# A change to a kernel

A Trainium2 kernel in Tile. Each change is traced through the code before it is run; then its result is given, and at the end why.

## The inputs

The reference program's inputs, by name, type and shape:

~~~text
x: float32 [16, 192, 64, 64]
L0_conv_m0: float32 [192, 3, 1]
L0_conv_m1: float32 [192, 3, 3]
L0_conv_m2: float32 [192, 3, 3]
L0_conv_m3: float32 [192, 1, 3]
L0_conv_b0: float32 [192, 3, 1]
L0_conv_b1: float32 [192, 3, 1]
L0_conv_b2: float32 [192, 3, 1]
L0_conv_b3: float32 [192, 1, 1]
L0_conv_f0: float32 [192, 3, 1]
L0_conv_f1: float32 [192, 3, 1]
L0_conv_f2: float32 [192, 3, 1]
L1_conv_W: float32 [192, 960]
L1_conv_b: float32 [192]
L2_conv_x_proj_weight: float32 [4, 38, 192]
L2_conv_dt_projs_weight: float32 [4, 192, 6]
L2_conv_dt_projs_bias: float32 [4, 192]
L2_conv_A_logs: float32 [768, 16]
L2_conv_Ds: float32 [768]
L3_conv_w3: float32 [192, 1, 3, 3]
L3_conv_w5: float32 [192, 1, 5, 5]
L3_conv_wh: float32 [192, 1, 1, 7]
L3_conv_wv: float32 [192, 1, 7, 1]
L3_conv_pw: float32 [192, 192]
L3_conv_gamma: float32 [192]
L3_conv_beta: float32 [192]
~~~

## The kernel

This version passes the check below. Parts that the changes do not touch are left out, as marked.

~~~python
from contextlib import ExitStack
import numpy as np
import concourse.bass as bass
import concourse.tile as tile
from concourse import mybir
from concourse.bass import ds
from concourse.masks import make_identity
from concourse._compat import with_exitstack
F32 = mybir.dt.float32
BF16 = mybir.dt.bfloat16
AF = mybir.ActivationFunctionType
ALU = mybir.AluOpType
AX = mybir.AxisListType
PSUM = bass.MemoryType.PSUM
DRAM = bass.MemoryType.DRAM
P = 128
C = 192
NT = 3
HW = 64
L = HW * HW
BLOCKS = [(0, 0), (1, 0), (0, 1), (1, 1), (2, 1), (1, 2), (2, 2)]
INTO = [[(n, ji) for n, (ji, jo) in enumerate(BLOCKS) if jo == j] for j in range(NT)]
NG = 6
GR = 96
K, N, R = 4, 16, 6
LC = 1024
NC_ = L // LC
ORDER = (1, 3, 0, 2)
RD = 2 * R
# ... lines 30 to 44 left out
class _Engines:
    def __init__(self, tc, in_order):
        nc = tc.nc
        of = (lambda e: _InOrder(tc, e)) if in_order else (lambda e: e)
        self.pe, self.act, self.dve = of(nc.tensor), of(nc.scalar), of(nc.vector)
        self.gps, self.sp = of(nc.gpsimd), of(nc.sync)
# ... lines 51 to 53 left out
    def later(self, call):
        if self.in_order:
            self._later.append(call)
# ... lines 57 to 66 left out
TANH = "exp_and_others"
SOFTPLUS = "softplus"
SIGMOID = "sigmoid_and_others"
@with_exitstack
def conv_preact_kernel(ctx: ExitStack, tc: tile.TileContext, a: dict):
    nc = tc.nc
    x_in = a["x"]
    out = a["out"]
    npair = x_in.shape[0]
    def row_tiles(ap):
        return ap.rearrange("(j p) l -> p j l", p=P)
    dram = ctx.enter_context(tc.tile_pool(name="dram", bufs=1, space=DRAM))
    x1_d = dram.tile([NT * P, L], F32, name="x1_d")
    S = HW + 6
    x3_d = dram.tile([npair, NT, P, S, S], F32, name="x3_d")
    y0_d = dram.tile([npair, P, L], F32, name="y0_d")
    z_d = dram.tile([npair, NT * P, L], F32, name="z_d")
    zstat_d = dram.tile([npair, P, NT * 2], F32, name="zstat_d")
# ... lines 85 to 90 stand in the diff
    BP = 96
    pick = const.tile([BP, 2 * N], BF16, name="pick")
    pick_mix = const.tile([BP, N, 2, 64], BF16, name="pick_mix")
    for part in range(3):
        rows = slice(32 * part, 32 * part + 32)
        nc.vector.tensor_copy(pick[rows, :], ident[rows, rows])
    for half in range(2):
        nc.vector.tensor_copy(
            pick_mix[:, :, half, :],
            pick[:, N * half : N * half + N].unsqueeze(2).to_broadcast([BP, N, 64]),
        )
    def load(name, shape, pool=const):
        t = pool.tile(shape, F32, name="t_" + name, tag="t_" + name)
        nc.sync.dma_start(out=t, in_=a[name])
        return t
    grp = load("grp", [P, len(BLOCKS), P])
    dtw = const.tile([32 + RD, K, NT, P], F32, name="t_dtw")
    for r in (0, 32):
        nc.sync.dma_start(out=dtw[r : r + RD], in_=a["dtw"])
    dtb = load("dtb", [P, K, NT])
    a_neg = load("alog", [P, K, NT, N])
    dsk = load("dsk", [P, K, NT])
    b1c = load("b1c", [P, NT])
# ... lines 114 to 131 left out
    nc.vector.tensor_tensor(dsk[:, 0, :], dsk[:, 0, :], dsk[:, 1, :], ALU.add)
    nc.vector.tensor_tensor(dsk[:, 2, :], dsk[:, 2, :], dsk[:, 3, :], ALU.add)
    nc.vector.tensor_tensor(dsk[:, 0, :], dsk[:, 0, :], dsk[:, 2, :], ALU.add)
    def exp_and_ln():
        tc.keep_in_program_order(nc.scalar.preload_act_table_set("natural_log_exp_and_others"))
    def softplus(o, v, pool, shape, bias=0.0):
        rows = shape[0]
        e = pool.tile([P] + shape[1:], F32, name="sp_e", tag="sp_e")[:rows]
        w1 = pool.tile([P] + shape[1:], F32, name="sp_w", tag="sp_w")[:rows]
        ln = pool.tile([P] + shape[1:], F32, name="sp_l", tag="sp_l")[:rows]
        nc.scalar.activation(e, v, AF.Abs, bias=bias)
        nc.scalar.activation(o, v, AF.Relu, bias=bias)
        nc.scalar.activation(e, e, AF.Exp, scale=-1.0)
        nc.scalar.activation(ln, e, AF.Ln, bias=1.0)
        nc.vector.tensor_scalar(w1, e, 1.0, -1.0, ALU.add, ALU.add)
        nc.gpsimd.tensor_tensor(e, e, w1, ALU.subtract)
        nc.gpsimd.tensor_tensor(ln, ln, e, ALU.add)
        nc.gpsimd.tensor_tensor(o, o, ln, ALU.add)
# ... lines 150 to 153 left out
    def input_stats(i, E, pool, bufs, ahead, rest):
        got = {}
        def load(u):
            if u < 8 * NT:
                j, c = divmod(u, 8)
                got[u] = pool.tile([P, 512], F32, name="f0x", tag="f0x", bufs=bufs)
                E.sp.dma_start(out=got[u], in_=row_tiles(x_in[i])[:, j, 512 * c : 512 * c + 512])
        for u in range(ahead):
            load(u)
        for u in range(8 * NT):
            for _ in range(rest):
                yield "l0"
            def stats(x=got.pop(u), j=u // 8, c=u % 8):
# ... lines 167 to 170 left out
    with tc.tile_pool(name="prep", bufs=1) as prep, tc.tile_pool(
        name="prep_ps", bufs=2, space=PSUM
    ) as pps, tc.tile_pool(name="f0", bufs=1) as f0:
        m12 = load("m12", [GR, 2, NG, GR], prep)
        m3 = load("m3", [GR, NG, 32], prep)
        mask12 = load("mask12", [GR, GR], prep)
        m0r = load("m0r", [GR, NG], prep)
        b012 = load("b012", [GR, 3, NG], prep)
        b3c = load("b3c", [P, NT], prep)
        f012 = load("f012", [GR, 3, NG], prep)
        w12 = prep.tile([GR, 2, NG, GR], F32, name="w12")
        w3 = prep.tile([GR, NG, 32], F32, name="w3")
        softplus(w12, m12, prep, [GR, 2, NG, GR])
        softplus(w3, m3, prep, [GR, NG, 32])
        softplus(sp0, m0r, prep, [GR, NG])
        nc.vector.tensor_tensor(
            w12.rearrange("p i g m -> p (i g) m"),
            w12.rearrange("p i g m -> p (i g) m"),
            mask12.unsqueeze(1).to_broadcast([GR, 2 * NG, GR]),
            ALU.mult,
        )
        nc.vector.tensor_tensor(
            w3, w3, mask12[:, 0:32].unsqueeze(1).to_broadcast([GR, NG, 32]), ALU.mult
        )
        nc.scalar.activation(tf, f012, AF.Tanh)
        for s, off in ((0, -0.5), (1, 0.5)):
            nc.vector.scalar_tensor_tensor(
                bias0[:, :, s], sp0, off, b012[:, 0, :], ALU.mult, ALU.add
            )
        for i, (src, dst) in enumerate(((bias0, bias1), (bias1, bias2))):
            for g in range(NG):
                pb = pps.tile([GR, 2], F32, name="pb", tag="pb")
                nc.tensor.matmul(pb, w12[:, i, g, :], src[:, g, :], start=True, stop=True)
                nc.vector.tensor_scalar(
                    dst[:, g, :], pb, b012[:, i + 1, g : g + 1], None, ALU.add
                )
        for j in range(NT):
# ... lines 208 to 213 left out
            nc.vector.tensor_scalar(bias3[:, j, :], pb3, b3c[:, j : j + 1], None, ALU.add)
        l0m = load("l0m", [P, NT, 24], prep)
        l0f = load("l0f", [P, NT, 9], prep)
        softplus(soft_r, l0m, prep, [P, NT, 24])
        nc.scalar.activation(tanh_r, l0f, AF.Tanh)
        m1_r = soft_r[:, :, 3:12].rearrange("p j (i k) -> p j i k", k=3)
        part = prep.tile([P, NT, 9], F32, name="l0p")
        part_v = part.rearrange("p j (i k) -> p j i k", k=3)
        def over_first(o, v):
            nc.vector.tensor_tensor(
                part_v, m1_r, v.unsqueeze(2).to_broadcast([P, NT, 3, 3]), ALU.mult
            )
            nc.vector.tensor_reduce(o, part_v, AX.X, ALU.add)
        nc.vector.tensor_tensor(
            mix_r.rearrange("p j (i k) -> p j i k", k=3),
            m1_r,
            tanh_r[:, :, 0:3].unsqueeze(2).to_broadcast([P, NT, 3, 3]),
# ... lines 231 to 233 left out
        for s, off in ((0, -0.5), (1, 0.5)):
            nc.vector.scalar_tensor_tensor(
                bias0_r[:, :, s, :], soft_r[:, :, 0:3], off, bias_r[:, :, 0:3], ALU.mult, ALU.add
            )
            over_first(bias1_r[:, :, s, :], bias0_r[:, :, s, :])
            nc.vector.tensor_tensor(
                bias1_r[:, :, s, :], bias1_r[:, :, s, :], bias_r[:, :, 3:6], ALU.add
            )
        wm = prep.tile([P, NG, P + GR], F32, name="wm")
        wt = prep.tile([GR, NG, 2 * P], F32, name="wt")
        nc.vector.memset(wt[:, :, P : P + GR], 0.0)
        def product(name, m, n, left_t, right):
            o = prep.tile([P, P], F32, name=name, tag=name, bufs=2)[:m, :n]
# ... lines 247 to 251 left out
        for g in range(NG):
            for _ in range(4):
                next(early)
            w1, w2 = w12[:, 0, g, :], w12[:, 1, g, :]
            w1_t = product("w1_t", GR, GR, w1, ident[:GR, :GR])
            w2_t = product("w2_t", GR, GR, w2, ident[:GR, :GR])
            into = prep.tile([GR, P], F32, name="into", tag="into", bufs=2)
            nc.vector.tensor_scalar(into[:, :GR], ident[:GR, :GR], tf[:, 0, g : g + 1], None, ALU.mult)
# ... lines 260 to 265 left out
            for o, n, m in ((0, GR, w1), (GR, GR, w12_), (2 * GR, 32, w123)):
# ... lines 267 to 269 left out
        for _ in early:
            pass
        nc.sync.dma_start(out=wm_d, in_=wm)
        nc.sync.dma_start(out=wt_d, in_=wt)
        w3x3 = load("w3x3", [P, NT, 3, 3], prep)
        w5x5 = load("w5x5", [P, NT, 5, 5], prep)
        w1x7 = load("w1x7", [P, NT, 7], prep)
        w7x1 = load("w7x1", [P, NT, 7], prep)
        nc.vector.memset(wc, 0.0)
        nc.vector.tensor_copy(wc[:, :, 1:6, 1:6], w5x5)
        for part, w in (
            (wc[:, :, 2:5, 2:5], w3x3),
            (wc[:, :, 3, :], w1x7),
            (wc[:, :, :, 3], w7x1),
        ):
            nc.vector.tensor_tensor(part, part, w, ALU.add)
        for j in range(NT):
            diag = prep.tile([P, AHEAD_PE, P], F32, name="diag", tag="diag", bufs=1)
            many = PE_TAPS if j else AHEAD_PE
            for t, (ty, tx) in enumerate(TAPS[:many]):
                nc.gpsimd.tensor_scalar(
# ... lines 291 to 296 stand in the diff
                return dram.tile(shape, dtype, name=f"{name}{n}")
            self.x2 = d("x2_d", [NT * P, L])
            self.b = d("b_d", [P, L])
            self.c = d("c_d", [P, L])
            self.dt = d("dt_d", [K * RD, L])
            self.bp = d("bp_d", [K, BP, L], BF16)
            self.cp = d("cp_d", [2 * 2 * N, L])
            self.dtp = d("dtp_d", [2 * RD, L])
            self.gm = const.tile([P, NT], F32, name=f"gm{n}")
            self.rstd = const.tile([P, NT], F32, name=f"rstd{n}")
            self.std = const.tile([P, NT], F32, name=f"std{n}")
    sets = [Made(n) for n in range(2)]
    x_gm = [const.tile([P, NT], F32, name=f"x_gm{n}") for n in range(2)]
    x_rstd = [const.tile([P, NT], F32, name=f"x_rstd{n}") for n in range(2)]
    over = ctx.enter_context(tc.tile_pool(name="over", bufs=1))
    X = over.tile([P, S, S], F32, name="X")
    Xt = over.tile([P, L], F32, name="Xt")
    zst = over.tile([P, NT, 8, 6], F32, name="zst")
    zmv = over.tile([P, NT, 2], F32, name="zmv")
    inside = slice(3, 3 + HW)
    nc.gpsimd.memset(X, 0.0)
    def rows_of(at, n):
        return X[:, 3 + at // HW : 3 + (at + n) // HW, inside]
    def image(ap):
        return ap.rearrange("p (h w) -> p h w", w=HW)
    def columns(ap):
        return ap.rearrange("p (h w) -> p w h", w=HW)
    def normalise(eng, o, v, gm, rstd, j):
        eng.tensor_scalar(o, v, gm[:, j : j + 1], rstd[:, j : j + 1], ALU.subtract, ALU.mult)
    def on_scalar(E, o, v, less, rstd, j):
        E.act.activation(o, v, AF.Identity, bias=less[:, j : j + 1])
        E.act.activation(o, o, AF.Copy, scale=rstd[:, j : j + 1])
    class Banks:
        def __init__(self, pool, many):
            self._pool, self._turn, self._many = pool, 0, many
        def __call__(self, name, which=None):
            if which is None:
                which = self._turn = (self._turn + 1) % self._many
            return self._pool.tile([P, 512], F32, name=name, tag=f"ps{which}")
    def group_norm(E, st, stat, ps, gm, rstd, tiles=range(NT), aside=None, std=None):
        m = len(tiles)
        mv = stat.tile([P, NT, 2], F32, name="mv", tag="mv")
        mean = stat.tile([P, NT], F32, name="mean", tag="mean")
        d2 = stat.tile([P, NT], F32, name="d2", tag="d2")
        half = stat.tile([P, NT], F32, name="half", tag="half")
        aside = E.in_order if aside is None else aside
        small = E.gps if aside else E.dve
        small.memset(half, -0.5)
        for j in tiles:
            E.dve.bn_aggr(mv[:, j, :], st[:, j, :, :].rearrange("p c s -> p (c s)"))
        mean, d2, half, mv = mean[:, :m], d2[:, :m], half[:, :m], mv[:, :m, :]
        gm, rstd = gm[:, :m], rstd[:, :m]
        if aside:
            E.act.copy(mean, mv[:, :, 0])
        else:
            E.dve.tensor_copy(mean, mv[:, :, 0])
        def mean_of(src):
            s = ps("gn_sum")
            for jo in tiles:
                into = [x for x in INTO[jo] if x[1] in tiles]
                for n, (b, ji) in enumerate(into):
                    E.pe.matmul(
                        s[:, jo : jo + 1],
                        grp[:, b, :],
                        src[:, ji : ji + 1],
# ... lines 362 to 367 left out
        if aside:
            E.act.activation(gm, s, AF.Copy, scale=1.0 / 6.0)
        else:
            E.dve.tensor_scalar(gm, s, 1.0 / 6.0, None, ALU.mult)
        small.tensor_tensor(d2, mean, gm, ALU.subtract)
        small.tensor_tensor(d2, d2, d2, ALU.mult)
        small.tensor_tensor(d2, d2, mv[:, :, 1], ALU.add)
        yield
        s = yield from mean_of(d2)
        if aside:
            E.act.activation(d2, s, AF.Copy, scale=1.0 / 6.0)
            E.gps.tensor_scalar(d2, d2, 1e-5, None, ALU.add)
        else:
            E.dve.tensor_scalar(d2, s, 1.0 / 6.0, 1e-5, ALU.mult, ALU.add)
        E.gps.tensor_tensor(rstd, d2, half, ALU.pow)
        if std is not None:
            E.gps.tensor_tensor(std, d2, rstd, ALU.mult)
    def along(main, side):
        for y in main:
            next(side, None)
            yield y
        yield from side
    def front(i, o, E, ps, deep, closing=None):
        with tc.tile_pool(name="f_st", bufs=1) as stat:
            sts = [stat.tile([P, NT, 8, 6], F32, name=f"fst{n}") for n in range(2)]
            gm1, rstd1 = (stat.tile([P, NT], F32, name=f"f{n}1") for n in ("gm", "rstd"))
            g0, r0 = x_gm[i % 2], x_rstd[i % 2]
            first = lambda: group_norm(E, x_st, stat, ps, g0, r0)
            side = iter(())
            if deep:
                yield from first()
            with tc.tile_pool(name="f0", bufs=1) as pool:
                if not deep:
                    gn = first()
                    if closing is not None:
                        side = closing(E, ps, pool)
                        for _ in range(3):
                            next(side)
                            next(gn, None)
                            yield
                    yield from gn
                yield from along(layer0(i, E, ps, deep, sts[0], g0, r0), side)
            yield from group_norm(E, sts[0], stat, ps, gm1, rstd1)
            yield
            with tc.tile_pool(name="f0", bufs=1) as pool:
                side = input_stats(i + 1, E, pool, 4, 2, 10) if deep else iter(())
                yield from along(layer1(o, E, ps, deep, sts[1], gm1, rstd1), side)
            yield from group_norm(E, sts[1], stat, ps, o.gm, o.rstd, std=o.std)
            yield
            yield from project(o, E, ps)
    def layer0(i, E, ps, deep, st, gm, rstd):
        with tc.tile_pool(name="l0w", bufs=1) as w_, tc.tile_pool(name="l0x", bufs=3) as xk, tc.tile_pool(
            name="l0", bufs=2
        ) as wk, tc.tile_pool(name="l0t", bufs=1) as tk:
            less = w_.tile([P, NT], F32, name="less")
            E.act.activation(less, gm, AF.Copy, scale=-1.0)
            wm = w_.tile([P, NG, P + GR], F32, name="wms")
            wt = w_.tile([GR, NG, 2 * P], F32, name="wts")
# ... lines 426 to 429 left out
            def tail_of(ci, lu, x, sg):
                j, c = divmod(ci, 8)
                E.gps.tensor_tensor(sg, lu[:, 0, :], lu[:, 1, :], ALU.add)
# ... lines 433 to 436 left out
                E.gps.tensor_tensor(lu, lu, sg.unsqueeze(1).to_broadcast([P, 2, 512]), ALU.mult)
# ... lines 438 to 442 left out
                E.act.activation(lu, lu, AF.Sigmoid, scale=-1.0)
                yield
                E.gps.tensor_tensor(sg, lu[:, 1, :], lu[:, 0, :], ALU.subtract)
# ... lines 446 to 450 left out
                E.gps.tensor_scalar(sg, sg, 1e-6, None, ALU.max)
                E.gps.tensor_tensor(x, x, sg, ALU.add)
                for _ in range(3):
                    yield
                E.later(lambda: E.dve.bn_stats(st[:, j, c, :], x))
                E.sp.dma_start(out=row_tiles(x1_d)[:, j, 512 * c : 512 * c + 512], in_=x)
                yield
            def stream(chunks, no):
                xs, xns, m0s, lus, tails = {}, {}, {}, {}, []
                def load(at):
                    if at < len(chunks):
                        ci = chunks[at]
                        j, c = divmod(ci, 8)
                        xs[ci] = xk.tile([P, 512], F32, name="l0_x", tag=f"l0_x{no}")
                        E.sp.dma_start(
                            out=xs[ci], in_=row_tiles(x_in[i])[:, j, 512 * c : 512 * c + 512]
                        )
                def norm(at):
                    if at < len(chunks):
                        ci = chunks[at]
                        xns[ci] = wk.tile([P, 512], F32, name="l0_xn", tag=f"l0_xn{no}")
                        on_scalar(E, xns[ci], xs[ci], less, rstd, ci // 8)
                units = [(ci, q) for ci in chunks for q in range(4)]
                def x_rows(u):
                    if u < len(units):
                        ci, q = units[u]
                        m0s[u] = wk.tile([P, 2, 512], F32, name="m0", tag=f"m0{no}")
                        for r in range(0, P, 32):
                            E.sp.dma_start(
                                out=m0s[u][r : r + 32, :, :],
                                in_=xns[ci][32 * q : 32 * q + 32, :]
                                .unsqueeze(1)
                                .to_broadcast([32, 2, 512]),
                            )
                def tanh(t, p, b, g, s, **kw):
                    E.table(TANH, SIGMOID)
                    E.act.activation(t, p, AF.Tanh, bias=biases[b][:, g, s : s + 1], **kw)
                def add(o, w, v):
                    E.pe.matmul(o, w, v, start=False, stop=True, skip_group_check=True)
                def out(ci, q, p, s):
                    rows = slice(32 * q, 32 * q + 32)
                    o, b = lus[ci][rows, s, :], bias3[rows, ci // 8, s : s + 1]
                    if deep and s:
                        E.dve.tensor_scalar(o, p[last, :], b, None, ALU.add)
                    else:
                        E.act.activation(o, p[last, :], AF.Identity, bias=b)
                def advance():
                    for g in list(tails):
                        if next(g, tails) is tails:
                            tails.remove(g)
                def first(u, s):
                    if u < len(units):
# ... lines 503 to 505 left out
                        tanh(v, v, 0, g, s, scale=sp0[:, g : g + 1])
                def close(before):
                    if before is not None:
                        ci, q, g, ba, t2 = before
                        for s in (1, 0):
                            add(ba[s], wt[:, g, P:], t2[:, s, :])
                            out(ci, q, ba[s], s)
                        if q == 3:
                            sg = tk.tile([P, 512], F32, name="sg", tag=f"sg{no}")
                            tails.append(tail_of(ci, lus.pop(ci), xs.pop(ci), sg))
# ... lines 516 to 518 left out
                norm(0)
# ... lines 520 to 526 left out
                for u, (ci, q) in enumerate(units):
# ... lines 528 to 530 left out
                    m0 = m0s.pop(u)
# ... lines 532 to 537 left out
                    ba = [ps(f"p{s}", 2 * no + s) for s in range(2)]
# ... lines 539 to 544 left out
                    if q == 2 and not late:
                        norm(at + 1)
                    yield "l0"
                    for s in (1, 0):
                        advance()
                        E.pe.matmul(ba[s], wm[:, g, GR:], m0[:, s, :], start=True, stop=True)
                        add(ba[s], wt[:, g, :P], t1[:, s, :])
# ... lines 552 to 555 left out
                        if late and s == 0:
                            norm(at + 1)
                        if q == 3 and s == 0:
                            xns.pop(ci)
# ... lines 560 to 566 left out
            def on_vector(chunks, no):
                bufs = lambda name, shape, n: wk.tile(shape, F32, name=name, tag=f"{name}_{no}", bufs=n)
                xs, xns, lus, tails = {}, {}, {}, []
# ... lines 570 to 574 left out
                def load(at):
                    if at < len(chunks):
                        j, c = divmod(chunks[at], 8)
                        xs[at] = bufs("v_x", [P, 512], 3)
                        E.sp.dma_start(
                            out=xs[at], in_=row_tiles(x_in[i])[:, j, 512 * c : 512 * c + 512]
                        )
                def begin_half(u):
                    if u < len(halves):
                        (ci, s), at = halves[u], u // 2
                        j = ci // 8
                        if s == 0:
                            xns[at] = bufs("v_xn", [P, 512], 2)
                            on_scalar(E, xns[at], xs[at], less, rstd, j)
                        x = xns[at]
# ... lines 590 to 592 left out
                        for k in range(3):
                            E.act.activation(
                                h[:, k, :],
                                x,
                                AF.Identity,
                                bias=bias1_r[:, j, s, k : k + 1],
                                scale=lin_r[:, j, k : k + 1],
                            )
                            E.act.activation(
# ... lines 602 to 604 left out
                                bias=bias0_r[:, j, s, k : k + 1],
                                scale=soft_r[:, j, k : k + 1],
                            )
                def madd(o, v, f, w):
                    E.dve.scalar_tensor_tensor(o, v, f, w, ALU.mult, ALU.add)
                def sum_of(o, vs, at, j, b):
                    f = [soft_r[:, j, at + k : at + k + 1] for k in range(3)]
                    E.dve.tensor_scalar(o, vs[:, 0, :], f[0], bias_r[:, j, b : b + 1], ALU.mult, ALU.add)
                    for k in (1, 2):
                        madd(o, vs[:, k, :], f[k], o)
                def advance():
                    for g in 2 * tails:
                        if g in tails and next(g, tails) is tails:
# ... lines 618 to 623 left out
                for u, (ci, s) in enumerate(halves):
                    j, at = ci // 8, u // 2
                    t, h = ts.pop(u), hs.pop(u)
# ... lines 627 to 662 left out
                    if s == 1:
                        xns.pop(at)
                        tails.append(tail_of(ci, lus.pop(at), xs.pop(at), bufs("v_sg", [P, 512], 1)))
                    advance()
                    yield "l0"
                while tails:
                    yield "l0"
                    advance()
                yield
            mine = VECTOR_CHUNKS if deep else 0
            streams = [stream(list(range(n, 8 * NT - mine, 2)), n) for n in range(2)] if deep else [
                stream(list(range(8 * NT)), 0)
            ]
            if deep:
                streams.append(on_vector(list(range(8 * NT - mine, 8 * NT)), 2))
            while streams:
                kind = None
                for g in list(streams):
                    kind = next(g, streams)
                    if kind is streams:
                        streams.remove(g)
                if streams:
                    yield kind
# ... lines 686 to 730 stand in the diff
                yield
            def advance():
                for g in list(after):
# ... lines 734 to 747 stand in the diff
                        for s, (dy, dx) in enumerate(((0, 0), (0, 1), (0, -1), (1, 0), (-1, 0))):
                            E.pe.matmul(
                                p,
                                w1[:, b, s, :],
                                xps[c][:, ji, 1 + dy : 9 + dy, 1 + dx : 65 + dx],
                                start=(n == 0),
                                stop=(n == last),
# ... lines 755 to 780 stand in the diff
                    for j in range(NT):
                        E.sp.dma_start(
                            out=xns[c][:, j, :],
# ... lines 784 to 797 stand in the diff
                for g in list(after):
                    if next(g, after) is after:
# ... lines 800 to 814 stand in the diff
                            p, proj[:, j, d0 : d0 + m], xns[c][:, j, :], start=(j == 0), stop=(j == NT - 1)
# ... lines 816 to 827 stand in the diff
        with tc.tile_pool(name="sp1", bufs=1) as one, tc.tile_pool(name="sp2", bufs=2) as two:
            nat = one.tile([P, L], F32, name="nat")
            E.sp.dma_start(out=nat[0:64, :], in_=o.b[0:64, :])
            E.sp.dma_start(out=nat[64:128, :], in_=o.c[0:64, :])
            bts, dts = {}, {}
            def load(m):
                if m < NC_:
                    bts[m] = two.tile([P, LC], F32, name="bt")
                    E.sp.dma_start(out=bts[m][64:128, :], in_=o.b[64:128, LC * m : LC * m + LC])
            def load_dt(m):
                if m < NC_:
                    dts[m] = one.tile([2 * RD, LC], F32, name="dtn")
                    E.sp.dma_start(
                        out=dts[m].rearrange("p (h w) -> p h w", w=LC // HW),
                        in_=image(o.dt[: 2 * RD, :])[:, :, 16 * m : 16 * m + 16],
                    )
            small, copy = (E.gps, E.act.copy) if E.in_order else (E.dve, E.dve.tensor_copy)
            load(0)
            load_dt(0)
            for _ in range(5):
                yield "act"
            for m in range(NC_):
                load(m + 1)
                cs = slice(LC * m, LC * m + LC)
                bt = bts.pop(m)
                ct = one.tile([P, LC], F32, name="ct")
                for rows, to in ((slice(0, 64), bt), (slice(64, 128), ct)):
                    (copy if to is ct else E.act.copy)(image(to[rows, :]), columns(nat[rows, :])[:, 16 * m : 16 * m + 16, :])
                    yield "act"
                E.sp.dma_start(out=o.cp[:, cs], in_=ct[64:128, :])
                dt = one.tile([2 * RD, LC], F32, name="dtt")
                copy(image(dt), dts.pop(m).rearrange("p (h w) -> p w h", w=LC // HW))
                for part in range(3):
                    h = one.tile([P, LC], BF16, name="part", tag=f"part{part}")
                    E.act.copy(h, bt)
# ... lines 863 to 868 left out
                    for at, k in enumerate(ORDER):
# ... lines 870 to 875 left out
        sp.dma_start(out=bp, in_=o.bp[k, :, at : at + LC])
        return bp
    def load_dt(sp, o, k, at):
        dt = over.tile([32 + RD, 512], F32, name="dt")
        src, r = (o.dtp, RD * (k // 2)) if k % 2 else (o.dt, RD * (2 + k // 2))
        for h in range(2):
            sp.dma_start(
                out=dt[32 * h : 32 * h + RD, :],
                in_=src[r : r + RD, at + 512 * h : at + 512 * h + 512],
            )
        return dt
    def make_delta(E, v, delta, dt, k, j):
        for h in range(2):
            rows = slice(32 * h, 32 * h + RD)
            E.pe.matmul(
                v[:, 512 * h : 512 * h + 512], dtw[rows, k, j, :], dt[rows, :], start=True, stop=True
            )
        E.table(SOFTPLUS)
        E.act.activation(delta, v, AF.Softplus, bias=dtb[:, k, j : j + 1])
    def load_first(E, o):
        k = ORDER[0]
        xn = over.tile([P, L], F32, name="xn")
        E.sp.dma_start(out=xn, in_=row_tiles(o.x2)[:, 0, :])
        dt = load_dt(E.sp, o, k, 0)
        return xn, load_bp(E.sp, o, k, 0), dt
    def begin(E, o, loaded, psum):
# ... lines 902 to 906 left out
        E.gps.tensor_tensor(image(du), image(delta), columns(xn)[:, : LC // HW, :], ALU.mult)
        return xn, bp, delta, du
    def scans(i, o, p3, st3, begun, nxt, closing):
        E = _Engines(tc, True)
        with ExitStack() as es:
            def pool(name, bufs, **kw):
                return es.enter_context(tc.tile_pool(name=name, bufs=bufs, **kw))
# ... lines 914 to 920 left out
            ps = Banks(pool("l2_ps", 1, space=PSUM), 2)
            todo = []
            for j in range(NT):
                for k in ORDER:
                    for m in range(NC_):
                        todo.append((j, k, (m if k < 2 else NC_ - 1 - m) * LC, m == 0))
            T = len(todo)
            total = T * N
            xns, state, bps, dts, made, ysum = {}, {}, {}, {}, {}, {}
# ... lines 930 to 941 left out
            def load_xn(j):
                if j < NT:
                    xns[j] = over.tile([P, L], F32, name="xn")
                    E.sp.dma_start(out=xns[j], in_=row_tiles(o.x2)[:, j, :])
            less = p3.tile([P, NT], F32, name="less")
            E.act.activation(less, o.gm, AF.Copy, scale=-1.0)
            def norm_xn(j, part, turn):
                if j < NT:
                    v = xns[j][:, LC * part : LC * part + LC]
                    if turn == 0:
                        E.act.activation(v, v, AF.Identity, bias=less[:, j : j + 1])
                    else:
                        E.act.activation(v, v, AF.Copy, scale=o.rstd[:, j : j + 1])
            def load_c(s):
# ... lines 956 to 959 left out
                for b, rows in {
# ... lines 961 to 963 left out
                }[j]:
                    r = row + N * b + n
                    E.sp.dma_start(
                        out=cb[rows, :],
                        in_=src[r : r + 1, at : at + LC].to_broadcast([rows.stop - rows.start, LC]),
                    )
            def step_rest(t):
# ... lines 971 to 973 left out
                make_delta(E, v, delta, dts.pop(t), k, j)
                yield
                du = over.tile([P, LC], F32, name="du", tag="du", bufs=2)
                E.gps.tensor_tensor(image(du), image(delta), seq(xns[j], k, at, LC), ALU.mult)
                made[t] = delta, du
            def decay(s):
# ... lines 980 to 983 left out
                E.act.activation(dA, made[t][0], AF.Exp, scale=a_neg[:, k, j, n : n + 1])
            def spread(s):
# ... lines 986 to 988 left out
                w = [
                    pick[:, n : n + 1].to_broadcast([BP, P]),
                    pick_mix[:, n, :, :].rearrange("p a b -> p (a b)"),
                    pick[:, N + n : N + n + 1].to_broadcast([BP, P]),
# ... lines 993 to 998 left out
            def scan(s):
# ... lines 1000 to 1003 left out
                dA, pbt, cb = dAs.pop(s), pbs.pop(s), cbs.pop(s)
# ... lines 1005 to 1008 left out
                E.dve.tensor_tensor_scan(
                    h[:, flip], dA[:, flip], pbt[:, flip], 0.0 if first else v, ALU.mult, ALU.add
                )
                E.act.copy(v, h[:, 0:1] if back else h[:, LC - 1 : LC])
                E.gps.tensor_tensor(h, h, cb, ALU.mult)
                if n % 4 == 1:
                    E.gps.dma_start(out=h, in_=hs[s - 1], accum_op=ALU.add)
            def add_up(s):
# ... lines 1017 to 1027 left out
                h = hs.pop(s)
                if n % 4 == 1:
                    hs.pop(s - 1)
                if n == 1:
                    ysum[t] = py.tile([P, LC], F32, name="ysum", tag="ysum")
                for c in range(LC // 512):
                    cs = slice(512 * c, 512 * c + 512)
                    E.pe.matmul(
                        ysum[t][:, cs], ident, h[:, cs], start=(n == 1), stop=(n == N - 1)
                    )
                if n == N - 1:
                    if k % 2:
                        E.act.copy(Xt[:, at : at + LC], ysum.pop(t))
                    elif k == 0:
                        E.act.activation(
                            rows_of(at, LC), image(ysum.pop(t)), AF.Identity, bias=o.gm[:, j : j + 1]
                        )
                    else:
                        E.act.copy(rows_of(at, LC), image(ysum.pop(t)))
            def images(t, which, c):
                j, k, at, first = todo[t]
                at += c
                if k == 0:
                    of = [
                        (skip[:, j, :], lambda: xns[j][:, at : at + 512]),
                        (ident, lambda: columns(Xt)[:, at // HW : at // HW + 8, :]),
                    ]
                elif k == 3:
                    of = [(ident, lambda: Xt[:, at : at + 512])]
                elif k == 2:
                    of = [(ident, lambda: rows_of(at, 512))]
# ... lines 1059 to 1061 left out
            def finish(j, c):
# ... lines 1063 to 1066 left out
                r0, r1 = (0 if c == 0 else 3 + 16 * c), (S if c == NC_ - 1 else 19 + 16 * c)
                E.sp.dma_start(out=x3_d[i, j][:, r0:r1, :], in_=X[:, r0:r1, :])
            xns[0], bps[0], *made[0] = begun
# ... lines 1070 to 1077 left out
            E.gps.tensor_tensor(gain, dsk[:, 0, :], o.std, ALU.add)
            for j in range(NT):
                E.act.activation(skip[:, j, :], ident, AF.Copy, scale=gain[:, j : j + 1])
            credit, held = 0, False
            fin = iter(())
            gstep = iter(())
            gm0, rstd0, less0 = (p3.tile([P, NT], F32, name=f"first{n}") for n in range(3))
            now = [0]
            def prepare():
                while now[0] < K * NC_ * 2 + 1:
                    yield
                yield from group_norm(E, st3, p3, ps, gm0, rstd0, range(2))
                E.act.activation(less0[:, 0:1], gm0[:, 0:1], AF.Copy, scale=-1.0)
            def stream():
                if nxt is not None:
                    yield from front(*nxt, E, ps, False, closing)
                    yield from along(split(nxt[1], E), prepare())
                else:
                    with tc.tile_pool(name="f0", bufs=1) as pool:
                        yield from closing(E, ps, pool)
                    yield from prepare()
                with tc.tile_pool(name="f0", bufs=1) as pool:
                    side = input_stats(i + 2, E, pool, 6, 4, 4) if i + 2 < npair else iter(())
                    yield from along(ahead(i, E, ps, less0, rstd0), side)
            fr = stream()
            for s in range(total):
# ... lines 1104 to 1116 left out
                if n == 4:
                    gstep = step_rest(t + 1) if t + 1 < T else iter(())
# ... lines 1119 to 1148 left out
    def ahead(i, E, ps, less, rstd):
        with tc.tile_pool(name="aw", bufs=1) as w_, tc.tile_pool(name="ax", bufs=3) as xk, tc.tile_pool(
            name="ag", bufs=2
        ) as gk, tc.tile_pool(name="am", bufs=3) as mk:
            diag = w_.tile([P, AHEAD_PE, P], F32, name="diag")
            E.sp.dma_start(out=diag, in_=diag_d[:, 0, :, :])
            wins, after = {}, []
            def load(u):
                if u < 8:
                    wins[u] = xk.tile([P, 14, S], F32, name="a_x")
                    E.sp.dma_start(out=wins[u], in_=x3_d[i, 0][:, 8 * u : 8 * u + 14, :])
            def norm(u, turn):
                if u < 8:
                    v = wins[u][:, max(3 - 8 * u, 0) : min(3 + HW - 8 * u, 14), inside]
                    if turn == 0:
                        E.act.activation(v, v, AF.Identity, bias=less[:, 0:1])
                    else:
                        E.act.activation(v, v, AF.Copy, scale=rstd[:, 0:1])
# ... lines 1167 to 1170 left out
            def done(u, p):
                yield
                for tap in TAPS[AHEAD_PE + AHEAD_GP :]:
                    E.later(
                        lambda tap=tap: E.dve.scalar_tensor_tensor(
                            image(p), window(u, tap), factor(tap), image(p), ALU.mult, ALU.add
                        )
                    )
                    yield
                yield
                y = mk.tile([P, 512], F32, name="a_y")
                E.act.copy(y, p)
                E.sp.dma_start(out=y0_d[i][:, 512 * u : 512 * u + 512], in_=y)
                wins.pop(u)
                yield
# ... lines 1186 to 1226 left out
        E.sp.dma_start(out=row_tiles(z_d[i])[:, jo, 1024 * c : 1024 * c + 1024], in_=z)
# ... lines 1228 to 1230 left out
        E.sp.dma_start(out=zstat_d[i], in_=zmv.rearrange("p j s -> p (j s)"))
# ... lines 1232 to 1234 left out
        for n, (b, ji) in enumerate(INTO[jo]):
# ... lines 1236 to 1273 left out
    def layer3(i, st3, o_next):
        E = _Engines(tc, True)
        units = [(c, j) for c in range(4) for j in range(1, NT)]
        own = PE_TAPS + GP_TAPS
        with tc.tile_pool(name="l3s", bufs=1) as stat, tc.tile_pool(name="l3y", bufs=2) as yk, tc.tile_pool(
            name="l3z", bufs=3
        ) as zk, tc.tile_pool(name="l3", bufs=2) as wk, tc.tile_pool(name="l3x", bufs=1) as xk, tc.tile_pool(
            name="l3_pt", bufs=3, space=PSUM
        ) as pt, tc.tile_pool(name="l3_pz", bufs=1, space=PSUM) as pz:
# ... lines 1283 to 1296 left out
            xps = {1: xp1, 2: X}
            gm = stat.tile([P, NT], F32, name="gm")
            rstd = stat.tile([P, NT], F32, name="rstd")
# ... lines 1300 to 1339 left out
            def add_side(u):
                if 0 <= u < len(units):
                    ps, g = pss[u], gs.pop(u)
                    for half in range(2):
                        for r in range(2):
                            rows = slice(64 * r, 64 * r + 64)
# ... lines 1346 to 1373 left out
            def z_act(key):
                c, jo, h = key
                if h == 0:
                    zs[c, jo] = zk.tile([P, 1024], F32, name="z")
# ... lines 1378 to 1424 left out
    def pair(i, q, more, begun, closing):
        with tc.tile_pool(name="st3", bufs=1) as p3:
# ... lines 1427 to 1431 left out
            with tc.tile_pool(name="zl", bufs=2) as pool:
# ... lines 1433 to 1443 left out
    def final(got, pool):
        with tc.tile_pool(name="fin", bufs=1) as fin, tc.tile_pool(
            name="fin_ps", bufs=1, space=PSUM
        ) as fps:
            same = load("same", [P, NT, NT, P], fin)
# ... lines 1449 to 1457 left out
            scale = fin.tile([P, NT], F32, name="scale")
# ... lines 1459 to 1461 left out
            def over_images(src):
                nc.vector.tensor_reduce(acc, src.rearrange("p i j -> p j i"), AX.X, ALU.add)
                ps = fps.tile([P, NT], F32, name="over", tag="over")
# ... lines 1465 to 1474 left out
            ps = over_images(zs[:, :, :, 0])
# ... lines 1476 to 1481 left out
            ps = over_images(dev)
# ... lines 1483 to 1487 left out
            with tc.tile_pool(name="last", bufs=4) as lp:
# ... lines 1489 to 1500 left out
    with tc.tile_pool(name="f_ps", bufs=1, space=PSUM) as ps:
        E0 = _Engines(tc, False)
        for _ in front(0, sets[0], E0, Banks(ps, 8), True):
            pass
        for _ in split(sets[0], E0):
            pass
    with tc.tile_pool(name="b_ps", bufs=1, space=PSUM) as ps:
# ... lines 1508 to 1525 left out
def _layout(v):
# ... lines 1527 to 1561 left out
        of = slice(b * C, (b + 1) * C)
# ... lines 1563 to 1584 left out
    same = (row[:, None] == row[None, :]).astype(f).reshape(NT, P, NT, P)
# ... lines 1586 to 1604 left out
~~~

## The check

Each version is built for the chip and then run in the instruction-level simulator with its race detector on. The run must end, and the outputs must be finite and agree with the reference within bounds. A version can fail by a data race, a semaphore race, a deadlock, NaN or inf, wrong values, a read of memory that it has not written, or a refusal by the build. The simulator fills memory that was never written with NaN and refuses most reads of bytes that still belong to an earlier tile. Tile gives a tile its slot at its first write; tiles of one tag take their slots in the order in which the code first writes them, while other ready work may be reordered; a deadlock over slots is found when the kernel is built. The race detector takes semaphore waits and drains, with what follows from them, as order. Queue order serves between TensorE's matmuls and transposes, except in the row-tile case below; on another engine it does not order a compute instruction's write after an earlier compute instruction's read, whatever the distance. It also counts as data races, when nothing orders them, two engines on one PSUM bank and 32-partition quadrant, reads included; two matmuls from different row tiles of one tiling mode into one bank and quadrant; and two Pool instructions in which different Q7 cores both read or both write the same 16 partitions, the cores being counted from each operand's start partition. A wait on an engine's compute instruction covers its earlier compute instructions. Most reads of SBUF or PSUM bytes last written under another tensor's name are refused, padding included.

## Change 1, to the kernel above

~~~diff
--- before.py
+++ after.py
@@ -85,6 +85,7 @@
     wm_d = dram.tile([P, NG, P + GR], F32, name="wm_d")
     wt_d = dram.tile([GR, NG, 2 * P], F32, name="wt_d")
     diag_d = dram.tile([P, NT, AHEAD_PE, P], F32, name="diag_d")
+    w1sum_d = dram.tile([P, len(BLOCKS), P], F32, name="w1sum_d")
     const = ctx.enter_context(tc.tile_pool(name="const", bufs=1))
     ident = const.tile([P, P], F32, name="ident")
     make_identity(nc, ident)
@@ -291,6 +292,12 @@
                     diag[:, t, :], ident, wc[:, j, ty, tx : tx + 1], None, ALU.mult
                 )
             nc.sync.dma_start(out=diag_d[:, j, :many, :], in_=diag[:, :many, :])
+        w1p = load("w1", [P, len(BLOCKS), 5, P], prep)
+        w1sum = prep.tile([P, len(BLOCKS), P], F32, name="w1sum")
+        nc.gpsimd.tensor_tensor(w1sum, w1p[:, :, 0, :], w1p[:, :, 1, :], ALU.add)
+        for t in (2, 3, 4):
+            nc.gpsimd.tensor_tensor(w1sum, w1sum, w1p[:, :, t, :], ALU.add)
+        nc.sync.dma_start(out=w1sum_d, in_=w1sum)
     class Made:
         def __init__(self, n):
             def d(name, shape, dtype=F32):
@@ -686,45 +693,58 @@
             yield
     def layer1(o, E, ps, deep, st, gm, rstd):
         with tc.tile_pool(name="l1w", bufs=1) as w_, tc.tile_pool(name="l1x", bufs=2) as xk, tc.tile_pool(
-            name="l1r", bufs=6
+            name="l1r", bufs=4
         ) as rk:
-            w1 = w_.tile([P, len(BLOCKS), 5, P], F32, name="w1s")
-            E.sp.dma_start(out=w1, in_=a["w1"])
-            xps, xrs, after = {}, {}, []
+            w1 = w_.tile([P, len(BLOCKS), 6, P], F32, name="w1s")
+            E.sp.dma_start(out=w1[:, :, :5, :], in_=a["w1"])
+            E.sp.dma_start(out=w1[:, :, 5, :], in_=w1sum_d)
+            b1e = w_.tile([P, NT], F32, name="b1e")
+            xps, after = {}, []
             def rows(c):
                 return max(8 * c - 1, 0), min(8 * c + 9, HW)
             def load(c):
                 if c < 8:
                     r0, r1 = rows(c)
                     xp = xps[c] = xk.tile([P, NT, 10, 66], F32, name="l1_xp")
-                    E.gps.memset(xp[:, :, :, 0:1], 0.0)
-                    E.gps.memset(xp[:, :, :, 65:66], 0.0)
-                    if c == 0:
-                        E.gps.memset(xp[:, :, 0, 1:65], 0.0)
-                    if c == 7:
-                        E.gps.memset(xp[:, :, 9, 1:65], 0.0)
+                    for e in (0, 65):
+                        E.act.copy(xp[:, :, :, e], gm.unsqueeze(2).to_broadcast([P, NT, 10]))
+                    if c in (0, 7):
+                        E.act.copy(
+                            xp[:, :, 9 if c else 0, 1:65], gm.unsqueeze(2).to_broadcast([P, NT, 64])
+                        )
                     for j in range(NT):
                         E.sp.dma_start(
                             out=xp[:, j, r0 - 8 * c + 1 : r1 - 8 * c + 1, 1:65],
                             in_=image(row_tiles(x1_d)[:, j, HW * r0 : HW * r1]),
                         )
-            def load_r(c):
-                if c < 8:
-                    for j in range(NT):
-                        xrs[c, j] = rk.tile([P, 512], F32, name="l1_xr")
-                        E.sp.dma_start(
-                            out=xrs[c, j], in_=row_tiles(x1_d)[:, j, 512 * c : 512 * c + 512]
-                        )
-            def norm(c, j):
-                if c < 8:
-                    r0, r1 = rows(c)
-                    v = xps[c][:, j, r0 - 8 * c + 1 : r1 - 8 * c + 1, 1:65]
-                    normalise(E.gps, v, v, gm, rstd, j)
+            def weights(jo):
+                for b, ji in INTO[jo]:
+                    w = w1[:, b, :, :]
+                    E.act.activation(w, w, AF.Copy, scale=rstd[:, ji : ji + 1])
+                    if ji == jo:
+                        E.gps.tensor_tensor(w1[:, b, 0, :], w1[:, b, 0, :], ident, ALU.add)
+                    yield
+            def constant(jo):
+                s = ps("l1_b")
+                for n, (b, ji) in enumerate(INTO[jo]):
+                    E.pe.matmul(
+                        s[:, 0:1],
+                        w1[:, b, 5, :],
+                        gm[:, ji : ji + 1],
+                        start=(n == 0),
+                        stop=(n == len(INTO[jo]) - 1),
+                    )
+                E.act.activation(
+                    b1e[:, jo : jo + 1], s[:, 0:1], AF.Identity, bias=b1c[:, jo : jo + 1], scale=-1.0
+                )
             def done(c, jo, p):
-                x = xrs.pop((c, jo))
-                yield
-                yield
-                E.dve.scalar_tensor_tensor(x, p, b1c[:, jo : jo + 1], x, ALU.add, ALU.add)
+                x = rk.tile([P, 512], F32, name="l1_r")
+                yield
+                yield
+                if deep:
+                    E.dve.tensor_scalar(x, p, b1e[:, jo : jo + 1], None, ALU.add)
+                else:
+                    E.act.activation(x, p, AF.Identity, bias=b1e[:, jo : jo + 1])
                 yield
                 E.later(lambda: E.dve.bn_stats(st[:, jo, c, :], x))
                 E.sp.dma_start(out=row_tiles(o.x2)[:, jo, 512 * c : 512 * c + 512], in_=x)
@@ -734,14 +754,16 @@
                     if next(g, after) is after:
                         after.remove(g)
             load(0)
-            load_r(0)
             yield
-            for j in range(NT):
-                norm(0, j)
-                yield
+            for _ in weights(0):
+                yield 0.7
+            yield
             for c in range(8):
                 at = 0
                 for jo in range(NT):
+                    more = weights(jo + 1) if c == 0 and jo + 1 < NT else iter(())
+                    if c == 0:
+                        constant(jo)
                     p = ps("l1_p")
                     n, last = 0, 5 * len(INTO[jo]) - 1
                     for b, ji in INTO[jo]:
@@ -755,26 +777,24 @@
                             )
                             n += 1
                             at += 1
-                            if at == 4:
+                            if at == 6:
                                 load(c + 1)
-                            if at == 8:
-                                load_r(c + 1)
-                            if at in (15, 20, 25):
-                                norm(c + 1, at // 5 - 3)
+                            if n % 2 == 1:
+                                next(more, None)
                             yield 0.5
                             advance()
                     after.append(done(c, jo, p))
             while after:
-                yield
+                yield 0.5
                 advance()
             yield
     def project(o, E, ps):
         with tc.tile_pool(name="pjw", bufs=1) as w_, tc.tile_pool(name="pjx", bufs=3) as xk:
-            less = w_.tile([P, NT], F32, name="less")
-            E.act.activation(less, o.gm, AF.Copy, scale=-1.0)
             proj = w_.tile([P, NT, 2 * P + K * RD], F32, name="projs")
             E.sp.dma_start(out=proj, in_=a["proj"])
+            less = w_.tile([P, NT], F32, name="less")
             xns = {}
+            outs = ((o.b, 0, P), (o.c, P, P), (o.dt, 2 * P, K * RD))
             def load(c):
                 if c < 8:
                     xns[c] = xk.tile([P, NT, 512], F32, name="pj_x")
@@ -784,14 +804,11 @@
                             in_=row_tiles(o.x2)[:, j, 512 * c : 512 * c + 512],
                         )
             after = []
-            def norm(c, j):
-                if c < 8:
-                    on_scalar(E, xns[c][:, j, :], xns[c][:, j, :], less, o.rstd, j)
-            def done(to, c, m, p):
+            def done(to, at, c, m, p):
                 yield
                 yield
                 r = xk.tile([P, 512], F32, name="pj_r", tag="pj_r")[:m]
-                E.act.copy(r, p)
+                E.act.activation(r, p, AF.Identity, bias=less[:m, at : at + 1])
                 E.sp.dma_start(out=to[:, 512 * c : 512 * c + 512], in_=r)
                 yield
             def advance():
@@ -800,15 +817,25 @@
                         after.remove(g)
             load(0)
             load(1)
-            for _ in range(3):
-                yield
+            yield
             for j in range(NT):
-                norm(0, j)
-                yield
+                E.act.activation(proj[:, j, :], proj[:, j, :], AF.Copy, scale=o.rstd[:, j : j + 1])
+            yield
+            s = ps("pj_b")
+            for at, (to, d0, m) in enumerate(outs):
+                for j in range(NT):
+                    E.pe.matmul(
+                        s[:m, at : at + 1],
+                        proj[:, j, d0 : d0 + m],
+                        o.gm[:, j : j + 1],
+                        start=(j == 0),
+                        stop=(j == NT - 1),
+                    )
+            E.act.activation(less[:, 0:2], s[:, 0:2], AF.Copy, scale=-1.0)
+            E.act.activation(less[: K * RD, 2:3], s[: K * RD, 2:3], AF.Copy, scale=-1.0)
+            yield
             for c in range(8):
-                for at, (to, d0, m) in enumerate(
-                    ((o.b, 0, P), (o.c, P, P), (o.dt, 2 * P, K * RD))
-                ):
+                for at, (to, d0, m) in enumerate(outs):
                     p = ps("pj_p")[:m]
                     for j in range(NT):
                         E.pe.matmul(
@@ -816,12 +843,11 @@
                         )
                         yield 0.57
                         advance()
-                    norm(c + 1, at)
-                    after.append(done(to, c, m, p))
+                    after.append(done(to, at, c, m, p))
                 xns.pop(c)
                 load(c + 2)
             while after:
-                yield
+                yield 0.5
                 advance()
             yield
     def split(o, E):
~~~

### Trace

1. Inventory, in the diff's order.
 - New DRAM tile `w1sum_d`. The prep phase loads `w1p`, sums five taps on Pool into `w1sum`, and stores it.
 - `layer1`: `w1s` grows to six slices, `b1e` is new, `xrs` and `norm` go, and pads are filled with `gm` by ACT. `rk` drops from 6 to 4 slots. `weights` and `constant` are new, and `constant` takes a PSUM tile from `ps`. `done` reads `p` on ACT when not deep.
 - The `c`/`jo` loop calls `constant(jo)` and `weights(jo + 1)` at `c == 0`.
 - `project`: `proj` is scaled by `o.rstd`, and a bias `less` is built through one `ps` tile. Input normalisation goes.

2. Who writes `w1sum_d` before its read? `w1p` is filled by one DMA from `a["w1"]`. `w1sum` is taps 0+1, then 2, 3, 4. Each Pool core works on its own partitions in every one of these adds, and Tile places the waits. The store covers all of [128, 7, 128]. The name is unchanged at the load in `layer1`, so the bytes are written.

3. Algebra of `layer1`. The old result was conv((x-gm)*rstd) + b1c + x, with zero pads. The new one is conv with w*rstd on x, plus `ident` on tap 0 when `ji == jo`. Tap 0 is `(0, 0)`, the centre. Slice 5 is scaled but receives no identity, so `constant` gives b1c - sum(w*rstd*gm). A pad holding `gm` cancels to zero. Each block belongs to exactly one `INTO[jo]`, so it is scaled once. The values agree.

4. Pads: `e` is 0 and 65, each [128, 3, 10]. At c=0 row 0 is filled, and the DMA fills rows 1 to 9. At c=7, r0=55 and r1=64 fill rows 0 to 8, and ACT fills row 9. A middle chunk, c=3, loads rows 23 to 32 into 0 to 9. Every cell is written.

5. Are the weights ready in trace order? `INTO` has 2, 3 and 2 blocks. `weights(0)` is exhausted first. For jo=0, n is odd five times, against three blocks of `weights(1)`. For jo=1 it is odd eight times, against two. All scaling is therefore traced before its `constant` and its matmuls, and Tile orders ACT, Pool and PE on `w1s`.

6. Space: `w1s` goes from 17920 to 21504 bytes, +3584. `rk` goes from 12288 to 8192, -4096. `b1e` needs 12 bytes before padding. Growth is absent or tiny. In prep, 17920 + 3584 bytes are added before `over` exists; its full total cannot be formed from the print.

7. `project`: rstd scales each input partition of `proj`, and the bias is -(proj*rstd)·gm. Three sequential accumulation groups use columns 0, 1, 2 of one bank. Each group ends before the next start clears the written bits, so no later matmul adds to an earlier column. The third group writes rows 0 to 47, and `less[: K * RD, 2:3]` reads just those. ACT reads of PSUM and its fp32 writes to SBUF are legal. Both reads of `s` are traced before the first `pj_p`. The values agree.

8. PSUM turns in the deep phase: eight banks, one per call. At c=0 the turn moves by two per `jo`, so a bank comes back after four tiles of `p`. `done` reads `p` at its third advance, long before that.

9. PSUM turns inside `scans`: `Banks(..., 2)`, one slot per tag. Call the banks X and Y. At c=0: s0=X, p0=Y, s1=X, p1=Y, s2=X, p2=Y. From c=1 onwards the tiles alternate X, Y. Before the change p0, p1, p2 alternated, so p0 was read during p1 and before p2 took its bank. Now p1 takes the bank of p0 directly.

10. Is p0 read in the trace before p1 is first written? `after.append(done(c, jo, p))` comes after p0's ten matmuls. Next come `constant(1)` on X, then p1's first matmul, `yield 0.5`, and `advance()`, which reaches the first bare yield of `done`. The second matmul's advance reaches the second yield. The third matmul's advance issues `E.act.activation(x, p, AF.Identity, ...)`. So p1's first write is traced three yields ahead of p0's only read, and both share one slot.

11. Can the scheduler simply let the ACT read pass? It could if nothing before it on ACT needed later PE work. In `scans`, `E = _Engines(tc, True)` wraps PE and ACT in `_InOrder`. While p1's first matmul waits for Y, later PE instructions wait behind it: `spread`, `make_delta`, `add_up`. The main loop traces scan steps at these yields. `scan(s)` has DVE read `pbt`, a product of `spread` on PE, then `E.act.copy(v, h...)`. If a spread traced after p1's first matmul feeds a scan whose copy is traced before p0's read, a ring closes. PE waits for slot Y, Y waits for ACT's read, ACT waits behind `copy(v)`, and that waits for DVE and PE. A `make_delta` in the window closes it too, since its Softplus on ACT reads matmuls issued behind p1.

12. How wide is the window? Three yields of 0.5, hence 1.5 units. The credit rule and the lead of `spread` over `scan` are in left-out lines, so the number of scan steps inside is not settled. The same window recurs with p1 and p2, and for each following pair. With 768 steps and well over that many yields in the stream, one or two steps per window is plausible.

13. Does `s` add a ring of its own? s1 takes X after s0 was read at once by ACT, and s1's read is traced immediately. At c=1 the first p takes X from s2, also already read. Those close.

14. `rk` with four slots: x is first written at the ACT read and freed after `bn_stats` and the store. With one result per 10 to 15 matmuls, four slots are enough. Deferred `bn_stats` through `E.later` needs only x.

15. Weighing: algebra, coverage, initialisation and space close. The one structural break is the odd number of extra bank turns at c=0 in the two-bank phase, which puts a slot's reuse ahead of its predecessor's read on engines held in program order. Whether the ring closes depends on the printed window and hidden leads; if it does, the build finds it. The forecast is a deadlock over slots, with a pass as the main alternative.

Verdict before the run: it deadlocks (chance of passing: 42 in 100).

### Result

The version deadlocked.

~~~text
DeadlockException: Deadlock detected!
Tile l1_p_14254 (needed by I-14255, InstMatmult from kernel.py::43) is waiting for a slot of tag 'ps0' of pool 'l2_ps' (bufs=1); all of that tag's slots are held by l1_p_14104.
Tile dt_14282 (needed by I-14283, InstDMACopy from kernel.py::43) is waiting for a slot of tag 'dt' (without tag= or offset=, a tile's tag is its name) of pool 'over' (bufs=1); all of that tag's slots are held by dt_13961.
If the tiles on a line above must be live at the same time, raise bufs= for their tag or give some of them another tag.
  line 1627, in kernel: with tile.TileContext(nc) as tc:
~~~

## Trying a fix

Steps 9 to 11 found it: `l1_p_14254` is the later tile of a pair at `c == 0`, `l1_p_14104` its predecessor on `ps0`, unread. `dt_14282` behind `dt_13961` is likely a consequence, through `make_delta` on PE. `constant` must stop advancing the turn; giving it the bank its `p` takes next does that.

~~~diff
--- before.py
+++ after.py
@@ -726,5 +726,5 @@
                     yield
             def constant(jo):
-                s = ps("l1_b")
+                s = ps("l1_b", (ps._turn + 1) % ps._many)
                 for n, (b, ji) in enumerate(INTO[jo]):
                     E.pe.matmul(
~~~

An explicit `which` leaves `_turn` alone, so consecutive `l1_p` tiles alternate between both banks. Each `s` shares its following `p`'s bank, and its ACT read is traced before that `p`. For `jo == 2` the bank's earlier `p` was read during the third matmul of the tile between. `project` already alternates, with `pj_b` read at once. The remaining risks are SBUF space, accuracy of the folded weights, and a hidden ring in left-out lines; a pass is likelier. Chance of passing: 80 in 100.

The patched version passed the check.

The pass confirms that the reuse of one bank by successive results was the fault, and that the `dt` wait, whose link through `make_delta` rested partly on left-out lines, went with it. The run was not on a chip and does not show which ACT instruction closed the ring. The patch cures the fault and keeps the whole change. It gives up the overlap of a result's first matmul with the read of its own `l1_b`.

## Why change 1 failed

A tag with one slot hands that slot on only after the last use of its holder, and tiles of a tag take it in written order. The check's text gives the order, and `Banks` with its one-buffer pool gives the single slot. Where PE and ACT are held in program order, a read written after the next tile's first write can close a ring. Before the change nothing took a turn between two results of `layer1`, so they alternated.

On a chip. The build stops while the instructions are being ordered, so no program exists and nothing reaches a chip.

The trace in hindsight. Steps 9 to 11 decided it: same tag for successive results, the read three yields late, and PE and ACT in order. Step 11 even names the `make_delta` ring that the `dt` line suggests.

Step 12 is false in "and for each following pair". From `c == 1` no `constant` is called and the results alternate, as step 9 says, so only two pairs have the window: the first with the second result and the second with the third.

Step 8 miscounts in "a bank comes back after four tiles of `p`". Only three results are made at two turns each, and from `c == 1` the turn moves by one, so the bank of the first result comes back with the seventh. Its conclusion stands.

Steps 11 and 12 rested on the left-out credit rule and the lead of `spread`. The first result settles that a ring closes, though not by which ACT instruction. No second fault showed, and the patched version keeps the folded weights, pads and biases.

To carry over. When a change adds a call to a round-robin allocator of single-slot tags, list the tag of each successive tile for every bank count in use, and check that a tile's last read is written before the next first write to its tag. A read written later is still safe where nothing that it waits for needs work held behind that write. This matters most where PE and the reading engine are held in program order.
